# A change to a kernel

A Trainium2 kernel in raw Bass. Each change is traced through the code before it is run; then its result is given, and at the end why.

## The inputs

From the reference program:

~~~python
kernel_name = 'mk_macaron_d1_jaxref_r8_e040f0'
~~~

The reference program's inputs, by name, type and shape:

~~~text
L0_attn_batch: float32 [32, 256, 128]
L0_attn_W_qkv: float32 [128, 384]
L0_attn_u_qkv: float32 [384]
L0_attn_sigma_qkv: float32 [1]
L0_attn_W_proj: float32 [128, 128]
L0_attn_u_proj: float32 [128]
L0_attn_sigma_proj: float32 [1]
L0_ffn_waff: float32 [8, 128]
L0_ffn_W1: float32 [8, 128, 512]
L0_ffn_b1: float32 [8, 512]
L0_ffn_W2: float32 [8, 512, 128]
L0_ffn_b2: float32 [8, 128]
L0_ffn_affinity_threshold: float32 []
~~~

## The kernel

This version passes the check below. Parts that the changes do not touch are left out, as marked.

~~~python
import numpy as np
import concourse.bass as bass
from concourse import mybir
from contextlib import ExitStack
F32 = mybir.dt.float32
BF16 = mybir.dt.bfloat16
I32 = mybir.dt.int32
ALU = mybir.AluOpType
ACT = mybir.ActivationFunctionType
AX = mybir.AxisListType
P = 128
D = 128
E, F = 8, 512
FC = F // P
B, S = 32, 256
TPB = S // P
T = B * S
NT = T // P
G = E + 1
NS = NT + G - 1
U = 8
BANK = 512
NSX = NS + U
XW = D + 4
H, HD = 16, 8
HP = H // 2
NQ = 4
ROWS = 96
MAGIC = 1.5 * 2 ** 23
LN_EPS = 1e-5
TIE = -1e-37
def ds(start, n):
    return bass.ds(start, n)
class Mem:
    def __init__(self, nc, ctx):
        self.nc, self.ctx, self.sems = nc, ctx, []
        ctx.callback(self.clear)
    def clear(self):
        if self.sems:
            for n in range(min(self.sems), max(self.sems) + 1):
                if n in self.sems and n - 1 not in self.sems:
                    end = n
                    while end in self.sems:
                        end += 1
                    self.nc.gpsimd.sem_clear(range(n, end))
            self.nc.all_engine_barrier()
    def sb(self, name, shape, dt=F32):
        return self.ctx.enter_context(self.nc.sbuf_tensor(name, shape, dt))
    def ps(self, name, shape, dt=F32):
        size = int(np.prod(shape[1:]))
        whole = self.ctx.enter_context(self.nc.psum_tensor(name, [P, -(-size // BANK) * BANK], dt))
        out = whole[:, 0:size]
        return out if len(shape) == 2 else out.rearrange("p (a b) -> p a b", a=shape[1])
    def sem(self, name):
        sem = self.ctx.enter_context(self.nc.semaphore(name))
        self.sems.append(sem.num)
        return sem
class Steps:
    def __init__(self, engine, sem):
        self.engine, self.sem, self.n = engine, sem, 0
    def step(self, ins):
        self.n += 1
        ins.then_inc(self.sem, 1)
        self.engine.wait_ge(self.sem, self.n)
def preamble(nc, m, io, c):
    ctx = ExitStack()
    with ctx:
# ... lines 68 to 100 left out
        N_SMALL = 10
        parts = (slice(0, 3 * D), slice(3 * D, 4 * D))
        @blk.sync
        def _(sp):
            for dst, src in [
                (waff_n[:, :], io["waff"]),
                (b1_chunks[:, :], io["b1"].rearrange("e (c p) -> (e c) p", p=P)),
                (b2_rows[:, :], io["b2"]),
                (w_raw[:, parts[0]], io["wqkv"]),
                (w_raw[:, parts[1]], io["wproj"]),
                (u_row[:, parts[0]], io["uqkv"].partition_broadcast(P)),
                (u_row[:, parts[1]], io["uproj"].partition_broadcast(P)),
                (sig[:, 0:1], io["sqkv"].partition_broadcast(P)),
                (sig[:, 1:2], io["sproj"].partition_broadcast(P)),
                (c.thr[:, :], io["thr"].partition_broadcast(P)),
            ]:
                sp.dma_start(dst, src).then_inc(w_in, 16)
            sp.dma_start(c.w2[:, 0:E, :, :], io["w2"].rearrange("e (c p) d -> p e c d", p=P)).then_inc(w_ffn, 16)
            sp.dma_start(c.w1[:, 0:E, :], io["w1"].rearrange("e d f -> d e f")).then_inc(w_ffn, 16)
            sp.wait_ge(filled, 3)
            sp.wait_ge(const_split, 3)
            for r in range(3):
                sp.dma_start(c.cst[r:r + 1, :, :], const_parts[:, r, :].unsqueeze(1)).then_inc(parts_out, 16)
            sp.wait_ge(parts_out, 16 * 3)
            sp.wait_ge(w_ffn, 32)
        @blk.gpsimd
        def _(pool):
            g = nc.gpsimd
            for n, eye in enumerate((c.ident, c.identb)):
                g.memset(eye[:, :], 0.0).then_inc(made, 1)
                pool.wait_ge(made, n + 1)
                g.affine_select(out=eye[:, :], in_=eye[:, :], compare_op=ALU.not_equal, fill=1.0,
                                base=0, pattern=[[-1, P]], channel_multiplier=1).then_inc(early, 1)
            g.memset(pick[:, :, :], 0.0).then_inc(picked, 1)
            pool.wait_ge(picked, 1)
            g.affine_select(out=pick[:, :, :], in_=pick[:, :, :], compare_op=ALU.not_equal, fill=-1.0,
                            base=-ROWS, pattern=[[-1, 2], [-2, 3]], channel_multiplier=1).then_inc(picked, 1)
            g.memset(c.ones[:, :], 1.0).then_inc(early, 1)
            g.memset(half[:, :], 0.5).then_inc(early, 1)
            g.memset(mhalf[:, :], -0.5).then_inc(early, 1)
            g.iota(iota_i[:, :], pattern=[[1, P]], base=0, channel_multiplier=0).then_inc(ints, 1)
            g.iota(part_i[:, :], pattern=[[0, 1]], base=0, channel_multiplier=1).then_inc(ints, 1)
            g.iota(tile_i[:, :], pattern=[[1, NT]], base=1, channel_multiplier=0).then_inc(ints, 1)
            g.iota(down_i[:, :], pattern=[[-1, E]], base=E, channel_multiplier=0).then_inc(ints, 1)
            g.memset(c.onesb[:, :], 1.0).then_inc(made, 1)
            g.memset(c.tri[:, :], 1.0).then_inc(made, 1)
            g.memset(c.tie[:, :, :], 0.0).then_inc(made, 1)
            g.memset(c.mask[:, :, :], 0.0).then_inc(made, 1)
            g.memset(c.w1[:, E, :], 0.0).then_inc(made, 1)
            g.memset(c.w2[:, E, :, :], 0.0).then_inc(made, 1)
            pool.wait_ge(made, 8)
            g.affine_select(out=c.tri[:, :], in_=c.tri[:, :], compare_op=ALU.is_gt, fill=0.0,
                            base=0, pattern=[[1, P]], channel_multiplier=-1).then_inc(made, 1)
            g.affine_select(out=c.tie[:, :, :], in_=c.tie[:, :, :], compare_op=ALU.is_ge, fill=TIE,
                            base=0, pattern=[[-P, TPB], [1, S]], channel_multiplier=-1).then_inc(made, 1)
            g.affine_select(out=c.mask[:, :, :], in_=c.mask[:, :, :], compare_op=ALU.is_ge, fill=-3e38,
                            base=0, pattern=[[0, 4], [-1, P]], channel_multiplier=1).then_inc(made, 1)
            for k in range(NQ):
                g.memset(c.vp[k][:, :, :, HD + 1:32], 0.0).then_inc(blank, 1)
                g.memset(c.vp[k][:, :, :, HD:HD + 1], 1.0).then_inc(blank, 1)
            pool.wait_ge(early, 5)
            pool.wait_ge(powask, 1)
            g.tensor_tensor(c.wnorm[:, :], sq[:, :], half[:, :], ALU.pow).then_inc(pows, 1)
            for n in range(2):
                pool.wait_ge(powask, n + 2)
                g.tensor_tensor(col[:, 8 + 2 * n:10 + 2 * n], col[:, 4:6], mhalf[:, :], ALU.pow).then_inc(pows, 1)
        @blk.scalar
        def _(act):
            act.wait_ge(selected, 1)
            for k in range(NQ):
                nc.scalar.activation(c.kb[k][ROWS:P, :, :, :], sel[ROWS:P, :].unsqueeze(1).unsqueeze(3).to_broadcast([P - ROWS, HP, 2, S]),
                                     ACT.Copy).then_inc(minus, 1)
            act.wait_ge(b1_t, 1)
            act.wait_ge(filled, 3)
            nc.scalar.activation(gelu_b1[:, :].rearrange("p (e w) -> p e w", e=E)[:, :, 0:E * FC:E],
                                 pm[0][:, 0:E * FC].rearrange("p (e f) -> p e f", e=E), ACT.Gelu).then_inc(b1_g, 1)
            nc.scalar.activation(c.b1t[:, 0:E, :], pm[0][:, 0:E * FC].rearrange("p (e f) -> p e f", e=E), ACT.Copy).then_inc(b1_kept, 1)
        @blk.tensor
        def _(pe):
            pe.wait_ge(w_in, 16 * N_SMALL)
            pe.wait_ge(early, 5)
            nc.tensor.transpose(pm[0][:, 0:E * FC], b1_chunks[:, :], c.ident[0:E * FC, 0:E * FC]).then_inc(b1_t, 1)
            nc.tensor.transpose(pm[1][:, 0:E], waff_n[:, :], c.ident[0:E, 0:E]).then_inc(small_t, 1)
            pe.wait_ge(ask, 1)
            nc.tensor.matmul(pm[1][:, 16:16 + E], c.ones[:, :], sq[:, :], start=True, stop=True).then_inc(told, 1)
            pe.wait_ge(ask, 2)
            nc.tensor.matmul(pm[4][:, 0:2], c.ones[:, :], col[:, 2:4], start=True, stop=True).then_inc(told, 1)
            pe.wait_ge(ask, 3)
            for w in range(2):
                last = nc.tensor.matmul(pm[5][:, parts[w]], v_bc[w][:, :], w_raw[:, parts[w]], start=True, stop=True)
            last.then_inc(told, 1)
            pe.wait_ge(ask, 4)
            nc.tensor.matmul(pm[4][:, 0:2], c.ones[:, :], col[:, 2:4], start=True, stop=True).then_inc(told, 1)
            pe.wait_ge(b1_g, 1)
            pe.wait_ge(w_ffn, 32)
            for n in range(E * FC):
                last = nc.tensor.matmul(pm[2][0:E, 0:D], gelu_b1[:, n * E:(n + 1) * E], c.w2[:, n // FC, n % FC, :],
                                        start=(n == 0), stop=(n == E * FC - 1))
            last.then_inc(k_done, 1)
            pe.wait_ge(ask, 5)
            nc.tensor.matmul(pm[3][0:G, 0:D], c.ones[0:E, 0:G], b2_rows[:, :], start=True, stop=True).then_inc(told, 1)
        @blk.vector
        def _(dve):
            v = nc.vector
            s = Steps(dve, vstep)
            dve.wait_ge(picked, 2)
            v.tensor_reduce(sel[:, :], pick[:, :, :], axis=AX.X, op=ALU.add).then_inc(selected, 1)
            for k in range(NQ):
                v.memset(c.kb[k][0:ROWS, :, :, :].bitcast(F32), 0.0).then_inc(minus, 1)
                v.memset(c.qs[k][ROWS:P, :, :].bitcast(F32), 0.0).then_inc(minus, 1)
            v.memset(gelu_b1[:, :], 0.0).then_inc(filled, 1)
            v.memset(c.b1t[:, E, :], 0.0).then_inc(filled, 1)
            v.memset(c.cst[:, :, :], 0.0).then_inc(filled, 1)
            dve.wait_ge(ints, 4)
            for dst, src in ((c.iota[:, :], iota_i[:, :]), (c.part[:, :], part_i[:, :]),
                             (c.tile1[:, :], tile_i[:, :]), (c.down[:, :], down_i[:, :])):
                s.step(v.tensor_copy(dst, src))
            dve.wait_ge(w_in, 16 * N_SMALL)
            dve.wait_ge(small_t, 1)
            s.step(v.tensor_copy(c.waff_t[:, :], pm[1][:, 0:E]))
            v.tensor_tensor(sq[:, :], c.waff_t[:, :], c.waff_t[:, :], ALU.mult).then_inc(ask, 1)
            dve.wait_ge(told, 1)
            v.tensor_copy(sq[:, :], pm[1][:, 16:16 + E]).then_inc(powask, 1)
            dve.wait_ge(pows, 1)
            dve.wait_ge(early, 5)
            s.step(v.tensor_tensor(prod[:, :], w_raw[:, :], u_row[:, :], ALU.mult))
            for w in range(2):
                s.step(v.tensor_reduce(col[:, w:w + 1], prod[:, parts[w]], axis=AX.X, op=ALU.add))
            v.tensor_tensor(col[:, 2:4], col[:, 0:2], col[:, 0:2], ALU.mult).then_inc(ask, 1)
            dve.wait_ge(told, 2)
            v.tensor_copy(col[:, 4:6], pm[4][:, 0:2]).then_inc(powask, 1)
            dve.wait_ge(pows, 2)
            s.step(v.tensor_tensor(col[:, 0:2], col[:, 0:2], col[:, 8:10], ALU.mult))
            s.step(v.tensor_scalar(v_bc[0][:, :], c.ones[:, :], col[:, 0:1], None, ALU.mult))
            v.tensor_scalar(v_bc[1][:, :], c.ones[:, :], col[:, 1:2], None, ALU.mult).then_inc(ask, 1)
            dve.wait_ge(told, 3)
            s.step(v.tensor_copy(u2[:, :], pm[5][:, :]))
            s.step(v.tensor_tensor(prod[:, :], u2[:, :], u2[:, :], ALU.mult))
            s.step(v.tensor_reduce(col[:, 4:5], prod[:, parts[0]], axis=AX.X, op=ALU.add))
            v.tensor_reduce(col[:, 5:6], prod[:, parts[1]], axis=AX.X, op=ALU.add).then_inc(powask, 1)
            dve.wait_ge(powask, 3)
            s.step(v.tensor_tensor(prod[:, :], w_raw[:, :], u2[:, :], ALU.mult))
            for w in range(2):
                s.step(v.tensor_reduce(col[:, 6 + w:7 + w], prod[:, parts[w]], axis=AX.X, op=ALU.add))
            v.tensor_tensor(col[:, 2:4], col[:, 6:8], col[:, 0:2], ALU.mult).then_inc(ask, 1)
            dve.wait_ge(told, 4)
            dve.wait_ge(pows, 3)
            s.step(v.tensor_tensor(col[:, 12:14], pm[4][:, 0:2], col[:, 10:12], ALU.mult))
            s.step(v.reciprocal(col[:, 12:14], col[:, 12:14]))
            s.step(v.tensor_tensor(col[:, 14:16], col[:, 12:14], sig[:, :], ALU.mult))
            for i, out in enumerate((c.wq, c.wk)):
                s.step(v.tensor_scalar(out[:, :].rearrange("p (r d g) -> p r d g", r=2, d=HD),
                                       w_raw[:, i * D:(i + 1) * D].rearrange("p (g r d) -> p r d g", r=2, d=HD),
                                       col[:, 14:15], None, ALU.mult))
            s.step(v.tensor_scalar(c.wv[:, :], w_raw[:, 2 * D:3 * D], col[:, 14:15], None, ALU.mult))
            s.step(v.tensor_scalar(c.wproj[:, :], w_raw[:, parts[1]], col[:, 15:16], None, ALU.mult))
            dve.wait_ge(k_done, 1)
            s.step(v.memset(own_rows[:, :], 0.0))
            s.step(v.tensor_copy(own_rows[0:E, :], pm[2][0:E, 0:D]))
            v.tensor_tensor(b2_rows[:, :], b2_rows[:, :], own_rows[0:E, :], ALU.add).then_inc(ask, 1)
            dve.wait_ge(told, 5)
            s.step(v.tensor_tensor(const_rows[:, :], pm[3][0:G, 0:D], own_rows[:, :], ALU.subtract))
            for r in range(3):
                rows = const_rows if r == 0 else rest_rows
                s.step(v.tensor_copy(const_parts[:, r, :], rows[:, :]))
                v.tensor_tensor(rest_rows[:, :], rows[:, :], const_parts[:, r, :], ALU.subtract).then_inc(const_split, 1)
                dve.wait_ge(const_split, r + 1)
def token_stats(nc, m, io, c, x_dram):
    ctx = ExitStack()
    with ctx:
        t = Mem(nc, ctx)
        TS = 4
        NB = NT // TS
        NX = 4
        x_row = [t.sb(f"ts_x{k}", [P, TS, XW]) for k in range(NX)]
        bn = t.sb("ts_bn", [P, 2, TS, 6])
        vare = t.sb("ts_vare", [P, 2, TS, 2])
        powers = t.sb("ts_powers", [P, TS, 2])
        xn = [t.sb(f"ts_xn{k}", [P, TS, D]) for k in range(2)]
        xn_t = [t.sb(f"ts_xnt{k}", [P, TS * P]) for k in range(2)]
        p_t = [t.ps(f"ts_pt{k}", [P, TS * P]) for k in range(2)]
        p_n = [t.ps(f"ts_pn{k}", [P, TS, E]) for k in range(2)]
        x_in = [t.sem(f"ts_in{k}") for k in range(NX)]
        x_out = [t.sem(f"ts_out{k}") for k in range(NX)]
        pad, bn_done, mv_done, var_done, rstd, xnorm_done, xn_done, tr, tr_out, num, num_out = (
            t.sem(f"ts_{n}") for n in "pad bn mv var rstd xnorm xn tr tro num numo".split())
        passed = t.sem("ts_passed")
        blk = ctx.enter_context(nc.Block())
        x_v = x_dram.rearrange("(b k p) d -> p b k d", k=TS, p=P)
        row_v = io["rows"].rearrange("(b k p) w -> p b k w", k=TS, p=P)
        def wait(eng, s, n):
            if not isinstance(n, int) or n > 0:
                eng.wait_ge(s, n)
        def run(eng, step):
            for k in range(NX):
                step(k, k, k == 0, False)
            with eng.Fori(1, NB // NX - 1) as i:
                for k in range(NX):
                    step(i * NX + k, k, False, False)
            for k in range(NX):
                step(NB - NX + k, k, False, k == NX - 1)
        @blk.sync
        def _(sp):
            def load(b, k, first, last):
                if not isinstance(b, int) or b >= NX:
                    sp.wait_ge(x_out[k], (b - k) * (16 // NX))
                    sp.sem_inc(passed, 1)
                    sp.wait_ge(xn_done, (b - (NX - 1)) * TS)
                    sp.sem_inc(passed, 1)
                    sp.wait_ge(xnorm_done, b - (NX - 1))
                    sp.sem_inc(passed, 1)
                sp.dma_start(x_row[k][:, :, 0:D], x_v[:, ds(b, 1), :, :]).then_inc(x_in[k], 16)
            run(sp, load)
        @blk.gpsimd
        def _(pool):
            g = nc.gpsimd
            g.memset(powers[:, :, 0:1], -0.5).then_inc(pad, 1)
            g.memset(powers[:, :, 1:2], 0.5).then_inc(pad, 1)
            for k in range(NX):
                g.memset(x_row[k][:, :, D + 3:XW], 0.0).then_inc(pad, 1)
            pool.wait_ge(pad, NX + 2)
            def roots(b, k, first, last):
                pool.wait_ge(var_done, b + 1)
                g.tensor_tensor(x_row[k][:, :, D + 1:D + 3], vare[:, k % 2, :, :], powers[:, :, :], ALU.pow).then_inc(rstd, 1)
                pool.wait_ge(rstd, b + 1)
                g.tensor_tensor(c.xnorm[:, ds(b * TS, TS)], x_row[k][:, :, D + 1], x_row[k][:, :, D + 2], ALU.mult).then_inc(xnorm_done, 1)
            run(pool, roots)
        @blk.scalar
        def _(act):
            act.wait_ge(pad, NX + 2)
            def numbers(b, k):
                act.wait_ge(num, b + 1)
                nc.scalar.activation(c.num[:, ds(b * TS, TS), :], p_n[k % 2][:, :, :], ACT.Copy).then_inc(num_out, 1)
            def step(b, k, first, last):
                act.wait_ge(rstd, b + 1)
                act.dma_start(row_v[:, ds(b, 1), :, :], x_row[k][:, :, :]).then_inc(x_out[k], 16)
                act.wait_ge(tr, b * TS + TS)
                nc.scalar.activation(xn_t[k % 2][:, :], p_t[k % 2][:, :], ACT.Copy).then_inc(tr_out, 1)
                if not first:
                    numbers(b - 1, (k - 1) % NX)
                if last:
                    numbers(b, k)
            run(act, step)
            for k in range(NX):
                act.wait_ge(x_out[k], 16 * (NB // NX))
        @blk.vector
        def _(dve):
            v = nc.vector
            def stats(b, k):
                q = k % 2
                dve.wait_ge(x_in[k], b * (16 // NX) + (16 - k * (16 // NX)))
                for j in range(TS):
                    v.bn_stats(bn[:, q, j, :], x_row[k][:, j, 0:D]).then_inc(bn_done, 1)
                dve.wait_ge(bn_done, b * TS + TS)
                dve.sem_inc(passed, 1)
                for j in range(TS):
                    v.bn_aggr(x_row[k][:, j, D:D + 2], bn[:, q, j, :]).then_inc(mv_done, 1)
                dve.wait_ge(mv_done, b * TS + TS)
                v.tensor_copy(vare[:, q, :, 1], x_row[k][:, :, D + 1])
                v.tensor_scalar(vare[:, q, :, 0], x_row[k][:, :, D + 1], LN_EPS, None, ALU.add).then_inc(var_done, 1)
            def norm(b, k):
                dve.wait_ge(rstd, b + 1)
                wait(dve, tr, (b - 1) * TS)
                for j in range(TS):
                    v.tensor_scalar(xn[k % 2][:, j, :], x_row[k][:, j, 0:D], x_row[k][:, j, D:D + 1],
                                    x_row[k][:, j, D + 1:D + 2], ALU.subtract, ALU.mult).then_inc(xn_done, 1)
            def step(b, k, first, last):
                if first:
                    stats(b, k)
                if not last:
                    stats(b + 1, (k + 1) % NX)
                norm(b, k)
            run(dve, step)
        @blk.tensor
        def _(pe):
            def project(b, k):
                q = k % 2
                pe.wait_ge(tr_out, b + 1)
                wait(pe, num_out, b - 1)
                for j in range(TS):
                    last = nc.tensor.matmul(p_n[q][:, j, :], xn_t[q][:, j * P:(j + 1) * P], c.waff_t[:, :],
                                            start=True, stop=True)
                last.then_inc(num, 1)
            def step(b, k, first, last):
                q = k % 2
                for j in range(TS):
                    pe.wait_ge(xn_done, b * TS + (j + 1))
                    nc.tensor.transpose(p_t[q][:, j * P:(j + 1) * P], xn[q][:, j, :], c.ident[:, :]).then_inc(tr, 1)
                if not first:
                    project(b - 1, (k - 1) % NX)
                if last:
                    project(b, k)
            run(pe, step)
def consts(nc, m):
    class C:
        pass
    c = C()
    c.ident, c.ones = m.sb("ident", [P, P]), m.sb("ones", [P, P])
    c.identb, c.onesb, c.tri = (m.sb(n, [P, P], BF16) for n in ("identb", "onesb", "tri"))
    c.tie = m.sb("tie", [P, TPB, S])
    c.mask = m.sb("mask", [P, 4, P], BF16)
    c.iota, c.part, c.tile1, c.down = m.sb("iota", [P, P]), m.sb("part", [P, 1]), m.sb("tile1", [P, NT]), m.sb("down", [P, E])
    c.w1, c.w2 = m.sb("w1", [P, G, F]), m.sb("w2", [P, G, FC, D])
    c.b1t = m.sb("b1t", [P, G, FC])
    c.cst = m.sb("cst", [P, G, D], BF16)
    c.waff_t, c.wnorm, c.thr = m.sb("waff_t", [P, E]), m.sb("wnorm", [P, E]), m.sb("thr", [P, 1])
    c.wq, c.wk, c.wv, c.wproj = (m.sb(n, [P, D]) for n in ("wq", "wk", "wv", "wproj"))
    c.num, c.xnorm = m.sb("num", [P, NT, E]), m.sb("xnorm", [P, NT])
    c.qs = [m.sb(f"qs{k}", [P, HP, S], BF16) for k in range(NQ)]
    c.kb = [m.sb(f"kb{k}", [P, HP, 2, S], BF16) for k in range(NQ)]
    c.vp = [m.sb(f"vp{k}", [P, TPB, H, 32]) for k in range(NQ)]
    c.gidx, c.sidx = m.sb("gidx", [P, NSX], I32), m.sb("sidx", [P, NSX], I32)
    c.eid = m.sb("eid", [1, NSX], I32)
    return c
def route(nc, m, c, tag):
    ctx = ExitStack()
    with ctx:
        t = Mem(nc, ctx)
        def sb(name, shape, dt=F32):
            return t.sb(f"{tag}_{name}", shape, dt)
        def sem(name):
            return t.sem(f"{tag}_{name}")
        GT = G * NT
        den = sb("den", [P, NT, E])
        AHEAD = 2 * TPB
        both = sb("both", [P, NT + AHEAD, 2 * E])
        aff, hot = both[:, 0:NT, 0:E], both[:, 0:NT, E:2 * E]
        amax, wmax, weight = sb("amax", [P, NT]), sb("wmax", [P, NT]), sb("weight", [P, NT, E])
        cell = sb("cell", [P, 8])
        batch_s = [sb(f"batch{k}", [P, TPB, 2 * E]) for k in range(2)]
        batch_t = [sb(f"batcht{k}", [P, 2 * S]) for k in range(2)]
        beats = [sb(f"beats{k}", [P, S]) for k in range(2)]
        rank, kept = sb("rank", [P, NT]), sb("kept", [P, NT])
        taken = sb("taken", [P, G, NT], BF16)
        total, upto = sb("total", [P, GT]), sb("upto", [P, GT])
        one_row = sb("one_row", [P, GT])
        ends, count, tiles, tile_end, start, shift = (sb(n, [P, G]) for n in ("ends", "count", "tiles", "tend", "start", "shift"))
        place, slot, row, colp = sb("place", [P, GT]), sb("slot", [P, NT]), sb("row", [P, NT]), sb("colp", [P, NT])
        eid_f = [sb(f"eidf{k}", [P, NSX]) for k in range(2)]
        NR = 4
        at_p = [sb(f"atp{k}", [P, NR, P], BF16) for k in range(2)]
        at_s = [sb(f"ats{k}", [P, NR, NS], BF16) for k in range(2)]
        at_t = [sb(f"att{k}", [P, NR, 2, NS], BF16) for k in range(2)]
        zero = sb("zero", [P, 2 * NS], BF16)
        lo, src, gsrc, away = sb("lo", [P, NS]), sb("src", [P, NS]), sb("gsrc", [P, NS]), sb("away", [P, NS])
        ps_sum = t.ps(f"{tag}_ps_sum", [P, 1])
        ps_t = [t.ps(f"{tag}_ps_t{k}", [P, 2 * S]) for k in range(2)]
        ps_b = [t.ps(f"{tag}_ps_b{k}", [P, TPB, S]) for k in range(2)]
        ps_pre = [t.ps(f"{tag}_ps_pre{k}", [P, 512]) for k in range(2)]
        ps_inv = t.ps(f"{tag}_ps_inv", [P, 2 * NS])
        vs, made = sem("vs"), sem("made")
        sum_ask, sum_got, e_ask, e_got = sem("sum_ask"), sem("sum_got"), sem("e_ask"), sem("e_got")
        hot_done, cut, tr, tr_out, row_b, ranked = (sem(n) for n in ("hot", "cut", "tr", "tro", "rowb", "ranked"))
        taken_done, counted, copied = sem("taken_done"), sem("counted"), sem("copied")
        s_done, onehot, put, inv = (sem(n) for n in ("s_done", "onehot", "put", "inv"))
        blk = ctx.enter_context(nc.Block())
        ROW_CREDIT = 2
        HB = GT // 2
        @blk.gpsimd
        def _(pool):
            nc.gpsimd.memset(both[:, NT:NT + AHEAD, :], 0.0).then_inc(made, 1)
            for k in range(2):
                nc.gpsimd.memset(batch_t[k][:, :], 0.0).then_inc(made, 1)
            nc.gpsimd.memset(zero[:, :], 0.0).then_inc(made, 1)
            nc.gpsimd.memset(one_row[:, :], 1.0).then_inc(made, 1)
            nc.gpsimd.memset(c.gidx[:, NS:NSX], 0).then_inc(made, 1)
            nc.gpsimd.memset(c.sidx[:, NS:NSX], 0).then_inc(made, 1)
        @blk.scalar
        def _(act):
            act.wait_ge(e_ask, 1)
            nc.scalar.activation(cell[:, 2:3], cell[:, 1:2], ACT.Exp, scale=-1.0).then_inc(e_got, 1)
            act.wait_ge(hot_done, 1)
            act.wait_ge(made, 7)
            for b in range(2):
                nc.scalar.activation(batch_s[b][:, :, :], both[:, b * TPB:(b + 1) * TPB, :], ACT.Copy).then_inc(cut, 1)
            with act.Fori(0, B // 2) as i:
                for k in range(2):
                    b = i * 2 + k
                    act.wait_ge(tr, b * 4 + 4)
                    act.wait_ge(row_b, b + 1)
                    nc.scalar.activation(batch_t[k][0:E, :], ps_t[k][0:E, :], ACT.Copy).then_inc(tr_out, 1)
                    nc.scalar.activation(batch_s[k][:, :, :], both[:, ds(b * TPB + 2 * TPB, TPB), :], ACT.Copy).then_inc(cut, 1)
        @blk.tensor
        def _(pe):
            pe.wait_ge(sum_ask, 1)
            nc.tensor.matmul(ps_sum[:, :], c.ones[:, :], cell[:, 0:1], start=True, stop=True).then_inc(sum_got, 1)
            pe.sem_inc(row_b, ROW_CREDIT)
            def as_rows(b, k):
                pe.wait_ge(cut, b + 1)
                for w in range(2):
                    for j in range(TPB):
                        nc.tensor.transpose(ps_t[k][0:E, w * S + j * P:w * S + (j + 1) * P],
                                            batch_s[k][:, j, w * E:(w + 1) * E], c.ident[:, :]).then_inc(tr, 1)
            as_rows(0, 0)
            with pe.Fori(0, B // 2) as i:
                for k in range(2):
                    b = i * 2 + k
                    as_rows(b + 1, (k + 1) % 2)
                    pe.wait_ge(tr_out, b + 1)
                    pe.wait_ge(ranked, b * TPB + TPB)
                    for j in range(TPB):
                        last = nc.tensor.matmul(ps_b[k][:, j, :], batch_t[k][:, S + j * P:S + (j + 1) * P],
                                                batch_t[k][:, 0:S], start=True, stop=True)
                    last.then_inc(row_b, 1)
            pe.wait_ge(taken_done, 2)
            flat = taken[:, :, :].rearrange("p g t -> p (g t)")
            for h in range(2):
                nc.tensor.matmul(ps_pre[h][:, 0:HB], c.onesb[:, :], flat[:, h * HB:(h + 1) * HB], start=True, stop=True).then_inc(counted, 1)
            for h in range(2):
                pe.wait_ge(copied, h + 1)
                nc.tensor.matmul(ps_pre[h][:, 0:HB], c.tri[:, :], flat[:, h * HB:(h + 1) * HB], start=True, stop=True).then_inc(counted, 1)
            nc.tensor.matmul(ps_inv[:, :], zero[:, 0:P], zero[:, :], start=True, stop=False, skip_group_check=True)
            pe.sem_inc(put, 2 * NR)
            with pe.Fori(0, NT // NR // 2) as i:
                for k in range(2):
                    pe.wait_ge(onehot, i * 2 + (k + 1))
                    for r in range(NR):
                        nc.tensor.matmul(ps_inv[:, :], at_p[k][:, r, :], at_t[k][:, r, :, :].rearrange("p a s -> p (a s)"),
                                         start=False, stop=False, skip_group_check=True).then_inc(put, 1)
            nc.tensor.matmul(ps_inv[:, :], zero[:, 0:P], zero[:, :], start=False, stop=True, skip_group_check=True).then_inc(inv, 1)
        @blk.vector
        def _(dve):
            v = nc.vector
            s = Steps(dve, vs)
            def bc(col, shape, axis):
                return col.unsqueeze(axis).to_broadcast(shape)
            full = [P, NT, E]
            s.step(v.tensor_tensor(den[:, :, :], bc(c.xnorm[:, :], full, 2), bc(c.wnorm[:, :], full, 1), ALU.mult))
            s.step(v.tensor_scalar(den[:, :, :], den[:, :, :], float(D) ** 0.5, 1e-9, ALU.mult, ALU.add))
            s.step(v.reciprocal(den[:, :, :], den[:, :, :]))
            s.step(v.tensor_tensor(aff, c.num[:, :, :], den[:, :, :], ALU.mult))
            v.tensor_reduce(cell[:, 0:1], aff, axis=AX.XY, op=ALU.add).then_inc(sum_ask, 1)
            s.step(v.tensor_reduce(amax[:, :], aff, axis=AX.X, op=ALU.max))
            s.step(v.tensor_tensor(weight[:, :, :], aff, bc(amax[:, :], full, 2), ALU.is_equal))
            s.step(v.tensor_tensor(weight[:, :, :], weight[:, :, :], bc(c.down[:, :], full, 1), ALU.mult))
            s.step(v.tensor_reduce(wmax[:, :], weight[:, :, :], axis=AX.X, op=ALU.max))
            v.tensor_tensor(hot, weight[:, :, :], bc(wmax[:, :], full, 2), ALU.is_equal).then_inc(hot_done, 1)
            dve.wait_ge(sum_got, 1)
            v.scalar_tensor_tensor(cell[:, 1:2], ps_sum[:, :], 1.0 / (T * E), c.thr[:, :], ALU.mult, ALU.subtract).then_inc(e_ask, 1)
            dve.wait_ge(e_got, 1)
            s.step(v.tensor_scalar(cell[:, 3:4], cell[:, 2:3], 1.0, None, ALU.add))
            s.step(v.reciprocal(cell[:, 4:5], cell[:, 3:4]))
            s.step(v.tensor_scalar(cell[:, 5:6], cell[:, 4:5], float(S), 4.0, ALU.mult, ALU.max))
            dve.sem_inc(ranked, 2 * TPB)
            with dve.Fori(0, B // 2) as i:
                for k in range(2):
                    b = i * 2 + k
                    dve.wait_ge(row_b, b + (1 + ROW_CREDIT))
                    for j in range(TPB):
                        dve.wait_ge(ranked, b * TPB + (j + 2 * TPB - 1))
                        v.scalar_tensor_tensor(beats[j][:, :], ps_b[k][:, j, :], amax[:, ds(b * TPB + j, 1)],
                                               c.tie[:, j, :], ALU.subtract, ALU.is_gt,
                                               accum_out=rank[:, ds(b * TPB + j, 1)]).then_inc(ranked, 1)
            dve.wait_ge(ranked, NT + 2 * TPB)
# ... lines 555 to 564 left out
            s.step(v.tensor_copy(count[:, :], ends[:, :]))
            s.step(v.tensor_tensor(count[:, 1:G], ends[:, 1:G], ends[:, 0:G - 1], ALU.subtract))
            s.step(v.tensor_scalar(tiles[:, :], count[:, :], 1.0 / P, (P - 1) / P - 0.49609375, ALU.mult, ALU.add))
            s.step(v.tensor_scalar(tiles[:, :], tiles[:, :], MAGIC, None, ALU.add))
            s.step(v.tensor_scalar(tiles[:, :], tiles[:, :], MAGIC, None, ALU.subtract))
            s.step(v.tensor_tensor_scan(tile_end[:, :], one_row[:, 0:G], tiles[:, :], 0.0, ALU.mult, ALU.add))
            s.step(v.tensor_tensor(start[:, :], tile_end[:, :], tiles[:, :], ALU.subtract))
            s.step(v.tensor_tensor(shift[:, :], count[:, :], ends[:, :], ALU.subtract))
            s.step(v.scalar_tensor_tensor(shift[:, :], start[:, :], float(P), shift[:, :], ALU.mult, ALU.add))
            grid = "p (g t) -> p g t"
            s.step(v.tensor_tensor(upto[:, :], upto[:, :], total[:, :], ALU.subtract))
            s.step(v.tensor_tensor(upto[:, :].rearrange(grid, g=G), upto[:, :].rearrange(grid, g=G),
                                   bc(shift[:, :], [P, G, NT], 2), ALU.add))
# ... lines 578 to 583 left out
            s.step(v.tensor_scalar(row[:, :], row[:, :], MAGIC, None, ALU.add))
            s.step(v.tensor_scalar(row[:, :], row[:, :], MAGIC, None, ALU.subtract))
            s.step(v.scalar_tensor_tensor(colp[:, :], row[:, :], float(-P), slot[:, :], ALU.mult, ALU.add))
            grid = [P, NR, NS]
# ... lines 588 to 612 left out
def experts(nc, m, io, c, tag, y_dram):
    ctx = ExitStack()
    with ctx:
        t = Mem(nc, ctx)
        def sem(name):
            return t.sem(f"{tag}_{name}")
        NU = NS // 2
        NR, NN, NX, NB = 8, 8, 3, 4
        NORM, TURN, FETCH, BEND = 4, 3, 4, 3
        IDS = 8
        x_row = [t.sb(f"{tag}_x{k}", [P, 2, XW]) for k in range(NR)]
        y_row = [t.sb(f"{tag}_y{k}", [P, 2, D]) for k in range(NR)]
        xn = [t.sb(f"{tag}_xn{k}", [P, D]) for k in range(NN)]
        xn_t = [t.sb(f"{tag}_xnt{k}", [P, 2, P]) for k in range(NX)]
        hid_t = [t.sb(f"{tag}_ht{k}", [P, FC, P]) for k in range(NB)]
        w1_own = [t.sb(f"{tag}_w1own{k}", [P, F]) for k in range(NB)]
# ... lines 629 to 632 left out
        y_out = [sem(f"yout{k}") for k in range(NR)]
        xn_done, x_tr, x_tr_out, up, gelu, down, y_done, w1_done = (
            sem(n) for n in ("xn", "xtr", "xtro", "up", "gelu", "down", "y", "w1"))
        blk = ctx.enter_context(nc.Block())
        rows = io["rows"]
        def wait(eng, s, n):
            if n > 0:
                eng.wait_ge(s, n)
        def experts_of(eng, j):
            n = min(IDS, NS - j)
            _, e = nc.values_load_multi_w_load_instructions(
                c.eid[0:1, j:j + n], engines=[eng.engine], min_val=0, max_val=E,
                skip_runtime_bounds_check_because="an id counts the experts, of E, that end at or before its tile: 0 to E")
            return e
        @blk.gpsimd
        def _(pool):
            def gather(j):
                s = (j // 2) % NR
                pool.indirect_dma_start(x_row[s][:, j % 2, :], None, rows,
                                        bass.IndirectOffsetOnAxis(ap=c.gidx[:, j:j + 1], axis=0)).then_inc(x_in[s], 16)
            for j in range(2 * NR):
                gather(j)
            for j in range(NS):
                s = (j // 2) % NR
                if j % 2 == 0:
                    pool.wait_ge(y_done, j // 2 + 1)
                pool.indirect_dma_start(y_dram, bass.IndirectOffsetOnAxis(ap=c.sidx[:, j:j + 1], axis=0),
                                        y_row[s][:, j % 2, :], None, bounds_check=T - 1, oob_is_err=False).then_inc(y_out[s], 16)
                if j + 2 * NR < NS:
                    gather(j + 2 * NR)
        @blk.sync
        def _(sp):
            for k in range(NR):
                sp.wait_ge(y_out[k], 32 * len(range(k, NU, NR)))
        @blk.scalar
        def _(act):
            a = nc.scalar
            def turn_x(i):
                act.wait_ge(x_tr, 2 * i + 2)
                wait(act, up, 2 * (i - NX) + 2)
                a.activation(xn_t[i % NX][:, :, :], ps_x[i % 2], ACT.Copy).then_inc(x_tr_out, 1)
            def bend(j, e):
                act.wait_ge(up, j + 1)
                wait(act, down, j - NB + 1)
                for f in range(FC):
                    last = a.activation(hid_t[j % NB][:, f, :], ps_h[j % NB][:, f, :], ACT.Gelu,
                                        bias=c.b1t[:, ds(e, 1), f])
                last.then_inc(gelu, 1)
            for i in range(-TURN, NU):
                if i + TURN < NU:
                    turn_x(i + TURN)
                for j in (2 * i + BEND, 2 * i + 1 + BEND):
                    if 0 <= j < NS:
                        if j % IDS == 0:
                            e = experts_of(act, j)
                        bend(j, e[j % IDS])
        @blk.tensor
        def _(pe):
            te = nc.tensor
            def turn_x(i):
                wait(pe, x_tr_out, i - 1)
                for j in (2 * i, 2 * i + 1):
                    pe.wait_ge(xn_done, j + 1)
                    te.transpose(ps_x[i % 2][:, j % 2, :], xn[j % NN][:, :], c.ident[:, :]).then_inc(x_tr, 1)
            def expand(j):
                pe.wait_ge(x_tr_out, j // 2 + 1)
                pe.wait_ge(w1_done, j + 1)
                wait(pe, gelu, j - NB + 1)
                for f in range(FC):
                    last = te.matmul(ps_h[j % NB][:, f, :], w1_own[j % NB][:, f * P:(f + 1) * P], xn_t[(j // 2) % NX][:, j % 2, :],
                                     start=True, stop=True, skip_group_check=True)
                last.then_inc(up, 1)
            def contract(j, e):
                out = ps_y[(j // 2) % 2][:, j % 2, :]
                pe.wait_ge(gelu, j + 1)
                wait(pe, y_done, j // 2 - 1)
                te.matmul(out, c.onesb[:, :], c.cst[:, ds(e, 1), :].rearrange("p a d -> p (a d)"), start=True, stop=False)
                for f in range(FC):
                    last = te.matmul(out, hid_t[j % NB][:, f, :], c.w2[:, ds(e, 1), f, :].rearrange("p a d -> p (a d)"),
                                     start=False, stop=(f == FC - 1))
                last.then_inc(down, 1)
            for i in range(-TURN, NU):
                if i + TURN < NU:
                    turn_x(i + TURN)
                for j in (2 * i, 2 * i + 1):
                    if 0 <= j + BEND < NS:
                        expand(j + BEND)
                    if j >= 0:
                        if j % IDS == 0:
                            e = experts_of(pe, j)
                        contract(j, e[j % IDS])
        @blk.vector
        def _(dve):
            v = nc.vector
            def norm(j):
                s = (j // 2) % NR
                if j % 2 == 0:
                    dve.wait_ge(x_in[s], 32 * (j // 2 // NR + 1))
                wait(dve, x_tr, j - NN + 1)
                x = x_row[s]
                v.tensor_scalar(xn[j % NN][:, :], x[:, j % 2, 0:D], x[:, j % 2, D:D + 1], x[:, j % 2, D + 1:D + 2],
                                ALU.subtract, ALU.mult).then_inc(xn_done, 1)
            def fetch(j, e):
                wait(dve, up, j - NB + 1)
                v.tensor_copy(w1_own[j % NB][:, :], c.w1[:, ds(e, 1), :].rearrange("p a f -> p (a f)")).then_inc(w1_done, 1)
            def finish(i):
                s = i % NR
                dve.wait_ge(down, 2 * i + 2)
                wait(dve, y_out[s], 32 * (i // NR))
                v.scalar_tensor_tensor(y_row[s][:, :, :], ps_y[i % 2], 0.5, x_row[s][:, :, 0:D], ALU.mult, ALU.add).then_inc(y_done, 1)
            for i in range(-NORM, NU):
                for j in (2 * i, 2 * i + 1):
                    if j + 2 * NORM < NS:
                        norm(j + 2 * NORM)
                    if 0 <= j + FETCH < NS:
                        if (j + FETCH) % IDS == 0:
                            e = experts_of(dve, j + FETCH)
                        fetch(j + FETCH, e[(j + FETCH) % IDS])
                if i >= 0:
                    finish(i)
def attention(nc, m, io, c, x_dram):
    ctx = ExitStack()
    with ctx:
# ... lines 756 to 759 left out
        PER_CG = 4
        NP = 12
        RING = 12
        LAG = 4
        QUERY_TILES = [[(1, 7)], [(1, 8)], [(1, 9)], [(1, 10)], [(1, 11)], [(2, 0)],
                       [(2, 1)], [(2, 2)], [(2, 3)], [(2, 4)], [(2, 5)], [(2, 6)]]
        SCALE = HD ** -0.5
        xa, xr, x2 = two("xa", [P, TPB, D + 2]), two("xr", [P, TPB, D]), two("x2", [P, TPB, XW])
        bn, vare = two("bn", [P, TPB, 6]), two("vare", [P, TPB])
        bn2, vare2 = two("bn2", [P, TPB, 6]), two("vare2", [P, TPB, 2])
        xn, xt = two("xn", [P, TPB, D]), two("xt", [P, S])
        xn2, x2t = two("xn2", [P, TPB, D]), two("x2t", [P, S])
        part, rest = two("part", [P, 6, S], BF16), two("rest", [P, 2 * S])
# ... lines 773 to 783 left out
        qkd = [nc.dram_tensor(f"at_qkd{k}", (6 * P, S), BF16, kind="Internal").ap() for k in range(2)]
        xa_in, xr_in, row_out = ([sem(f"{n}{k}") for k in range(2)] for n in ("xa_in", "xr_in", "row_out"))
        qk_in, m_in = ([sem(f"{n}{k}") for k in range(NQ)] for n in ("qk_in", "m_in"))
        part_out = [sem(f"part_out{k}") for k in range(2)]
        (zeroed, mv1, bnd1, var1, rstd1, xn_done, xt_tr, xt_out, qk_mm, a_done, r_done, b_done, part_done,
         v_mm, v_out, pre_done, maxed, cuts, mp_done, mt_tr, mt_out, main_done, exped, masked, pv_done, ot_out,
         otr, rd, on_done, ont_tr, ont_out, proj_mm, x2_done, bnd2, mv2, var2, rstd2, xn2_done, x2t_tr, x2t_out, num_mm,
         num_out) = (sem(n) for n in (
             "zeroed mv1 bnd1 var1 rstd1 xn_done xt_tr xt_out qk_mm a_done r_done b_done part_done "
             "v_mm v_out pre_done maxed cuts mp_done mt_tr mt_out main_done exped masked pv_done ot_out "
             "otr rd on_done ont_tr ont_out proj_mm x2_done bnd2 mv2 var2 rstd2 xn2_done x2t_tr x2t_out num_mm "
             "num_out").split())
        xnorm_done = sem("xnorm")
        passed = sem("passed")
        NZ = 2 + 3
        blk = ctx.enter_context(nc.Block())
        x_v = x_dram.rearrange("(b k p) d -> p b k d", k=TPB, p=P)
        row_v = io["rows"].rearrange("(b k p) w -> p b k w", k=TPB, p=P)
        def wait(eng, s, n, most=None):
            if isinstance(n, int):
                n = n if most is None else min(n, most)
                if n <= 0:
                    return
            eng.wait_ge(s, n)
        def dma_count(b, slots, each=1):
            return lambda k: b * (16 * each // slots) + (16 * each - (k % slots) * (16 * each // slots))
        def turns(turn):
            for b in range(-4, NQ):
                turn(b, b % NQ, lambda o, b=b: 0 <= b + o < B)
            yield
            for b in range(B - NQ, B + 2):
                turn(b, b % NQ, lambda o, b=b: 0 <= b + o < B)
            yield
        def run(eng, turn):
            emit = turns(turn)
            next(emit)
            with eng.Fori(1, B // NQ - 1) as i:
                for k in range(NQ):
                    turn(i * NQ + k, k, lambda o: True)
            next(emit)
        @blk.sync
        def _(sp):
            sp.wait_ge(zeroed, NZ)
            def turn(b, k, has):
                if has(4):
                    wait(sp, xn_done, (b + 3) * TPB)
                    sp.dma_start(xa[k % 2][:, :, 0:D], x_v[:, ds(b + 4, 1), :, :]).then_inc(xa_in[k % 2], 16)
                if has(0):
                    wait(sp, x2_done, b - 1)
                    sp.dma_start(xr[k % 2][:, :, :], x_v[:, ds(b, 1), :, :]).then_inc(xr_in[k % 2], 16)
                if has(3):
                    n, q, h = b + 3, (k + 3) % NQ, (k + 1) % 2
                    wait(sp, part_done, n + 1)
                    sp.sem_inc(passed, 1)
                    wait(sp, main_done, (n - NQ + 1) * NP)
                    sp.sem_inc(passed, 1)
                    wait(sp, qk_in[(q + 2) % NQ], dma_count(n - 2, NQ, 12)(q + 2))
                    for r in range(2):
                        sp.dma_start(qkd[h][6 * 64 * r:6 * 64 * (r + 1), :].rearrange("(t w) n -> w t n", t=6),
                                     part[h][64 * r:64 * r + 64, :, :]).then_inc(part_out[h], 16)
                    wait(sp, part_out[h], dma_count(n, 2, 2)(h))
                    src = qkd[h].rearrange("(a g) n -> a g n", g=HP)
                    for r in range(2):
                        for row, size in ((0, 24), (24, 16), (40, 8)):
                            to, k0 = 48 * r + row, 48 * (r + 1) - size
                            sp.dma_start(kb[q][to:to + size, :, r, :], src[k0:k0 + size, :, :]).then_inc(qk_in[q], 16)
                if has(-2):
                    wait(sp, rstd2, b - 1)
                    sp.dma_start(row_v[:, ds(b - 2, 1), :, :], x2[k % 2][:, :, :]).then_inc(row_out[k % 2], 16)
            run(sp, turn)
            for k in range(2):
                sp.wait_ge(row_out[k], 16 * (B // 2))
        @blk.gpsimd
        def _(pool):
            g = nc.gpsimd
            g.memset(mhalf[:, :], -0.5).then_inc(zeroed, 1)
            g.memset(powers[:, :, 0:1], -0.5).then_inc(zeroed, 1)
            g.memset(powers[:, :, 1:2], 0.5).then_inc(zeroed, 1)
            for k in range(2):
                g.memset(x2[k][:, :, D + 3:XW], 0.0).then_inc(zeroed, 1)
            def turn(b, k, has):
                for u in range(NP):
                    if has(0):
                        wait(pool, exped, b * NP + (u + 1))
                        pool.sem_inc(passed, 1)
                        n = 4 if u % 3 == 2 else 2
                        tile = pt[u % RING][:, :].rearrange("p (h q) -> p h q", h=n)[:, :, 0:P]
                        g.affine_select(out=tile, in_=tile, compare_op=ALU.is_ge, fill=0.0, base=0,
                                        pattern=[[0, n], [1, P]], channel_multiplier=-1).then_inc(masked, 1)
                    if u == 1 and has(-2):
                        n, q = b - 2, k % 2
                        wait(pool, var2, n + 1)
                        g.tensor_tensor(x2[q][:, :, D + 1:D + 3], vare2[q][:, :, :], powers[:, :, :], ALU.pow).then_inc(rstd2, 1)
                        wait(pool, rstd2, n + 1)
                        g.tensor_tensor(c.xnorm[:, ds(n * TPB, TPB)], x2[q][:, :, D + 1], x2[q][:, :, D + 2], ALU.mult).then_inc(xnorm_done, 1)
                    if u == 5 and has(3):
                        q = (k + 1) % 2
                        wait(pool, b_done, b + 4)
                        g.tensor_tensor(part[q][:, 2:4, :], rest[q][:, :].rearrange("p (a n) -> p a n", a=2), part[q][:, 1:5:3, :],
                                        ALU.subtract).then_inc(part_done, 1)
                    if u == 5 and has(1):
                        n, q = b + 1, (k + 1) % 2
                        wait(pool, maxed, (n + 1) * NP)
                        pool.sem_inc(passed, 1)
                        flat = mx[q][:, :, :, :].rearrange("p j r g -> p j (r g)")
                        g.tensor_copy(mp[q][:, :, 0, :], flat).then_inc(cuts, 1)
                        wait(pool, cuts, n * 3 + 1)
                        g.tensor_tensor(nr[q][:, :, :], flat, mp[q][:, :, 0, :], ALU.subtract).then_inc(cuts, 1)
                        wait(pool, cuts, n * 3 + 2)
                        pool.sem_inc(passed, 1)
                        g.tensor_copy(mp[q][:, :, 1, :], nr[q][:, :, :]).then_inc(cuts, 1)
                        wait(pool, cuts, n * 3 + 3)
                        g.tensor_tensor(mp[q][:, :, 2, :], nr[q][:, :, :], mp[q][:, :, 1, :], ALU.subtract).then_inc(mp_done, 1)
                    if u == 8 and has(4):
                        wait(pool, var1, b + 5)
                        g.tensor_tensor(xa[k % 2][:, :, D + 1], vare[k % 2][:, :], mhalf[:, :], ALU.pow).then_inc(rstd1, 1)
            run(pool, turn)
# ... lines 901 to 960 left out
        def _(pe):
            te = nc.tensor
            def turn(b, k, has):
# ... lines 964 to 1011 left out
                def small(u):
                    if u == 0 and has(3):
                        wait(pe, xn_done, (b + 4) * TPB)
                        wait(pe, mt_out, b + 1)
                        if isinstance(b, int):
                            wait(pe, v_out, b + 3)
                        for j in range(TPB):
                            te.transpose(mi[0][:, j * P:(j + 1) * P], xn[(k + 1) % 2][:, j, :], c.ident[:, :]).then_inc(xt_tr, 1)
                    if u == 3 and has(-2):
                        wait(pe, xn2_done, (b - 1) * TPB)
# ... lines 1022 to 1027 left out
                    if u == 6 and has(-2):
                        wait(pe, x2t_out, b - 1)
                        wait(pe, v_out, b + 4, B)
                        pe.sem_inc(passed, 1)
                        for j in range(TPB):
                            last = te.matmul(mi[0][:, j * E:(j + 1) * E], x2t[k % 2][:, j * P:(j + 1) * P], c.waff_t[:, :],
# ... lines 1034 to 1060 left out
                    if u == 8 and has(1):
                        wait(pe, mp_done, b + 2)
                        wait(pe, v_out, b + 4, B)
                        wait(pe, num_out, b - 1)
                        pe.sem_inc(passed, 1)
                        for j in range(TPB):
                            last = te.transpose(mi[0].bitcast(BF16)[0:3 * H, j * P:(j + 1) * P],
# ... lines 1068 to 1082 left out
        def _(dve):
            v = nc.vector
            def spread(x, bns, bnd):
                for j in range(TPB):
                    v.bn_stats(bns[:, j, :], x[:, j, 0:D]).then_inc(bnd, 1)
            def statistics(n, x, bns, var, bnd, mv, done, keep):
                for j in range(TPB):
                    wait(dve, bnd, n * TPB + (j + 1))
                    dve.sem_inc(passed, 1)
                    v.bn_aggr(x[:, j, D:D + 2], bns[:, j, :]).then_inc(mv, 1)
                wait(dve, mv, n * TPB + TPB)
                if keep:
                    v.tensor_copy(var[:, :, 1], x[:, :, D + 1])
                v.tensor_scalar(var[:, :, 0] if keep else var[:, :], x[:, :, D + 1], LN_EPS, None, ALU.add).then_inc(done, 1)
            def normalise(out, x, done):
                for j in range(TPB):
                    v.tensor_scalar(out[:, j, :], x[:, j, 0:D], x[:, j, D:D + 1], x[:, j, D + 1:D + 2],
                                    ALU.subtract, ALU.mult).then_inc(done, 1)
            def turn(b, k, has):
                for u in range(NP):
# ... lines 1103 to 1121 left out
                    if u == 3 and has(3):
# ... lines 1123 to 1125 left out
                        v.tensor_tensor(rest[h][:, :].rearrange("p (a n) -> p a n", a=2), mi[0].rearrange("p (a n) -> p a n", a=2), part[h][:, 0:6:5, :],
                                        ALU.subtract).then_inc(r_done, 1)
                    if u == 5 and has(-1):
                        q = (k - 1) % 2
# ... lines 1130 to 1141 left out
                    if u == 10 and has(4):
                        wait(dve, rstd1, b + 5)
                        wait(dve, xt_tr, (b + 3) * TPB)
                        normalise(xn[k % 2], xa[k % 2], xn_done)
                    if u == 9 and has(-1):
                        q = (k - 1) % 2
# ... lines 1148 to 1157 left out
def macaron(nc, io, out):
    ctx = ExitStack()
    with ctx:
        m = Mem(nc, ctx)
        c = consts(nc, m)
        io["rows"] = nc.dram_tensor("rows", (T, XW), F32, kind="Internal").ap()
        x1 = nc.dram_tensor("x1", (T, D), F32, kind="Internal").ap()
# ... lines 1165 to 1171 left out
_INS = {
# ... lines 1173 to 1186 left out
def kernel(**inputs):
# ... lines 1188 to 1191 left out
    for short, (name, shape) in _INS.items():
        a = np.ascontiguousarray(inputs[name]).reshape(shape)
        arrays[f"in_{short}_dram"] = a
        io[short] = nc.dram_tensor(f"in_{short}_dram", shape, mybir.dt.from_np(a.dtype), kind="ExternalInput").ap()
    out = nc.dram_tensor("out_0_dram", (T, D), F32, kind="ExternalOutput").ap()
# ... lines 1197 to 1200 left out
~~~

## The check

Each version is built for the chip and then run in the instruction-level simulator with its race detector on. The run must end, and the outputs must be finite and agree with the reference within bounds. A version can fail by a data race, a semaphore race, a deadlock, NaN or inf, wrong values, a read of memory that it has not written, or a refusal by the build. The simulator fills memory that was never written with NaN and refuses most reads of bytes that still belong to an earlier tile. The race detector takes semaphore waits and drains, with what follows from them, as order. Queue order serves between TensorE's matmuls and transposes, except in the row-tile case below; on another engine it does not order a compute instruction's write after an earlier compute instruction's read, whatever the distance. It also counts as data races, when nothing orders them, two engines on one PSUM bank and 32-partition quadrant, reads included; two matmuls from different row tiles of one tiling mode into one bank and quadrant; and two Pool instructions in which different Q7 cores both read or both write the same 16 partitions, the cores being counted from each operand's start partition. A wait on an engine's compute instruction covers its earlier compute instructions. Most reads of SBUF or PSUM bytes last written under another tensor's name are refused, padding included.

## Change 1, to the kernel above

~~~diff
--- before.py
+++ after.py
@@ -323,6 +323,12 @@
                 pool.wait_ge(var_done, b + 1)
                 g.tensor_tensor(x_row[k][:, :, D + 1:D + 3], vare[:, k % 2, :, :], powers[:, :, :], ALU.pow).then_inc(rstd, 1)
                 pool.wait_ge(rstd, b + 1)
+                pool.sem_inc(passed, 1)
+                wait(pool, tr, (b - 1) * TS)
+                pool.sem_inc(passed, 1)
+                for j in range(TS):
+                    g.tensor_scalar(xn[k % 2][:, j, :], x_row[k][:, j, 0:D], x_row[k][:, j, D:D + 1],
+                                    x_row[k][:, j, D + 1:D + 2], ALU.subtract, ALU.mult).then_inc(xn_done, 1)
                 g.tensor_tensor(c.xnorm[:, ds(b * TS, TS)], x_row[k][:, :, D + 1], x_row[k][:, :, D + 2], ALU.mult).then_inc(xnorm_done, 1)
             run(pool, roots)
         @blk.scalar
@@ -355,21 +361,13 @@
                 dve.sem_inc(passed, 1)
                 for j in range(TS):
                     v.bn_aggr(x_row[k][:, j, D:D + 2], bn[:, q, j, :]).then_inc(mv_done, 1)
+                wait(dve, rstd, b - 1)
+                dve.sem_inc(passed, 1)
                 dve.wait_ge(mv_done, b * TS + TS)
                 v.tensor_copy(vare[:, q, :, 1], x_row[k][:, :, D + 1])
                 v.tensor_scalar(vare[:, q, :, 0], x_row[k][:, :, D + 1], LN_EPS, None, ALU.add).then_inc(var_done, 1)
-            def norm(b, k):
-                dve.wait_ge(rstd, b + 1)
-                wait(dve, tr, (b - 1) * TS)
-                for j in range(TS):
-                    v.tensor_scalar(xn[k % 2][:, j, :], x_row[k][:, j, 0:D], x_row[k][:, j, D:D + 1],
-                                    x_row[k][:, j, D + 1:D + 2], ALU.subtract, ALU.mult).then_inc(xn_done, 1)
             def step(b, k, first, last):
-                if first:
-                    stats(b, k)
-                if not last:
-                    stats(b + 1, (k + 1) % NX)
-                norm(b, k)
+                stats(b, k)
             run(dve, step)
         @blk.tensor
         def _(pe):
~~~

### Trace

1. The diff, hunk by hunk.
 - Hunk 1 (Pool, `roots`): after `pool.wait_ge(rstd, b + 1)` come a `passed` increment, `wait(pool, tr, (b - 1) * TS)`, another `passed` increment, and four `g.tensor_scalar` writing `xn[k % 2][:, j, :]` from `x_row[k]`, each raising `xn_done`. The `c.xnorm` product now follows them.
 - Hunk 2a (DVE, `stats`): `wait(dve, rstd, b - 1)` and a `passed` increment go between the `bn_aggr` loop and the `mv_done` wait.
 - Hunk 2b (DVE): `norm` goes, with its waits on `rstd` and `tr`. `step` becomes `stats(b, k)` only, so the one-batch lead goes too.
 No tile, bank or semaphore is created.

2. Constants: NT = 64, TS = 4, NB = 16, NX = 4. `run` gives b = 0..3 as integers, then `Fori(1, 3)`, that is i = 1, 2 with b = 4..11, then b = 12..15. In all of them b % 4 = k, so k % 2 is b % 2.

3. Does `stats(b, k)` still run once per batch with the right load count? Formerly `first` ran stats(0), each trip ran b+1, and the last ran none: 16 calls. Now there are 16 calls, b = 0..15. The wait is `b * 4 + (16 - k * 4)`: b=0 gives 16; b=5, k=1 gives 20+12 = 32; b=15, k=3 gives 60+4 = 64. These are full multiples of 16, one per load into slot k, and load b+4 into that slot cannot be issued before batch b is consumed. The counts agree.

4. Hunk 1, inputs. Are the bytes read by the new Pool instructions written and ordered? Columns 0:D come from the load; DVE waited on `x_in[k]`. Column D comes from `bn_aggr`; DVE waited `mv_done >= b*4+4` before the instruction that raises `var_done`, and Pool waits `var_done >= b+1`. Column D+1 is rewritten by Pool's own `pow`, and `pool.wait_ge(rstd, b + 1)` stands between. The Trainium skill's GPSIMD page warns that consecutive Pool instructions are no barrier between Q7 cores; here the wait exists, and every operand starts at partition 0, so each core keeps its own 16 partitions. This closes at the `rstd` wait.

5. Hunk 1, output. Is `xn[k % 2]` free when Pool writes it? Its last reader is the transpose of batch b-2. `wait(pool, tr, (b - 1) * TS)`: b=0 and b=1 give -4 and 0, skipped, and both buffers are fresh. b=2 waits for 4, the transposes of batch 0. b=5 waits for 16, batches 0..3. b=15 waits for 56, batches 0..13. The last transpose of batch b-2 is number (b-1)*4 exactly. The write after the older Pool write to the same buffer is ordered as well, since the transpose waited on `xn_done`. No gap remains.

6. Are four `xn_done` increments per batch still read correctly? PE waits `b * TS + (j + 1)`; Pool raises 1, 2, 3, 4 in queue order for b=0 and 61..64 for b=15. Only Pool increments it now, so no second engine can meet the wait. SP waits `(b - 3) * TS`: at b=4 that is 4, batch 0 complete; at b=15 it is 48, batches 0..11.

7. Did the load lose an ordering because `xn_done` moved from DVE to Pool? Load b overwrites columns 0:D of slot k, read by `bn_stats` of b-4 on DVE and by Pool's normalisation of b-4. The latter is covered directly. For the former, Pool raised `xn_done` for b-4 only after `var_done >= b-3`, and DVE raised that after waiting `bn_done`. The outgoing row DMA is covered by `x_out[k] >= (b-k)*4`: b=4 gives 16, b=15 gives 48. So the load is ordered after all three.

8. Columns D..D+2 of a reused slot: `bn_aggr` of b on DVE overwrites what Pool read for b-4, both as pointer scalars and in the `c.xnorm` product. DVE has waited for load b, which waited `xn_done >= (b-3)*4` and `xnorm_done >= b-3`. For b=4 those are 4 and 1, the batch 0 counts. Pool's `pow` of b follows through `var_done`. Moving the product after the normalisation changes only its time; its operands stay. Ordered.

9. Hunk 2a: with `norm` gone from DVE, what protects `vare[:, q]`? Batch b rewrites what `pow` of b-2 read. The new `wait(dve, rstd, b - 1)`: b=2 waits 1, `pow` of batch 0; b=3 waits 2; b=15 waits 14, batch 13. It stands ahead of both `vare` writes. For b=0 and 1 there is no earlier reader. Had the removed `rstd` wait had no successor, this would have been a race; the new line closes it exactly.

10. `bn[:, q]`: `bn_stats` of b overwrites what `bn_aggr` of b-2 read. DVE waited `mv_done >= (b-2)*4+4` inside stats(b-2). The `mv_done` wait survives after the inserted lines, and still precedes the reads of column D+1. The first `vare` write (`tensor_copy`) has no increment of its own but sits before the `tensor_scalar` that raises `var_done`; a wait on an engine's compute instruction covers its earlier compute instructions.

11. Could the changed waits form a cycle? DVE at b needs load b and `pow` of b-2. Load b needs Pool finished with b-4 and the row DMA of b-4. Pool at b needs DVE at b and transposes of b-2. PE's transposes of b-2 need Pool's `xn` of b-2 and, by queue position, `project(b-4)`. That asks for `tr_out >= b-3`, ACT's copy of b-4, and `num_out` of b-6. ACT at b-4 needs `rstd` of b-4, its transposes, and `num` of b-5. Every edge goes to the same batch earlier in the chain or to a lower batch. At the tail b=15: Pool waits `tr >= 56`, PE reaches those with `xn_done <= 56`, then transposes 57..64 follow, and `last` drains both projections. No cycle appears.

12. ACT and PE orders not in the diff: does the ACT row DMA read a column that Pool writes? It waits `rstd >= b+1` and then only reads; the new Pool instructions write `xn`, not `x_row`. The PSUM tiles `p_t` and `p_n` gain no accessor, so bank order is as it was.

13. Semaphore `passed`: is a shared increment a hazard? Pool joins SP and DVE in raising it, and no printed line of `token_stats` waits on it, so no wait can be met by a mixed increment. It is cleared by `Mem.clear`, registered before the Block is entered and therefore run after the Block closes. Increments are 36 + 32 + 32 = 100.

14. Legality: `g.tensor_scalar` takes an fp32 [128, 128] SBUF input, two fp32 [128, 1] SBUF pointer scalars and an SBUF output. GpSimd cannot touch PSUM, and none is used. The Trainium skill does not list `tensor_scalar` under the Pool operations, though elementwise work there is described as slower, not barred; the arithmetic is subtract then multiply in fp32 as before. Addresses are static and 4-byte aligned. A small uncertainty stays on the builder's acceptance. The `tr` wait with a register `b` has the form the removed DVE wait had, now lowered on Pool beside its other expressions.

15. Weighing: no fault was found. The riskiest new access is DVE's rewrite of `vare[:, q]` without the old `norm` wait, closed by `wait(dve, rstd, b - 1)`; next is Pool's write of `xn[k % 2]`, closed by `wait(pool, tr, (b - 1) * TS)`. The forecast is that the version passes, with leftover doubt about the Pool instruction form.

Verdict before the run: it passes the check (chance of passing: 89 in 100).

### Result

The version passed the check.

## Why change 1 passed

A near version failed with a data race:

~~~text
RaceCondition: Single-core race (core 0)
WRITE(ts_vare) without proper synchronization with prior op READ(ts_vare) which is Pool instruction #45, but this WRITE is only synchronized with Pool instructions through #38.
Prior Instruction I-433 :  PL TensorTensor wait:S[ts_var]>=1 out=[dt.float32@ts_x0_set+129:[[528, 128], [132, 4], [1, 2]]] in=[dt.float32@ts_vare_set:[[16, 128], [1, 8]], dt.float32@ts_powers_set:[[8, 128], [1, 8]]] op=AluOpType.pow  update:S[ts_rstd]++1
Current Instruction I-805 : DVE TensorCopy wait:S[ts_mv]>=12 out=[dt.float32@ts_vare_set+1:[[16, 128], [2, 4]]] in=[dt.float32@ts_x2_set+129:[[528, 128], [132, 4]]] 
~~~

From that version to this one:

~~~diff
--- before.py
+++ after.py
@@ -362,4 +362,6 @@
                 for j in range(TS):
                     v.bn_aggr(x_row[k][:, j, D:D + 2], bn[:, q, j, :]).then_inc(mv_done, 1)
+                wait(dve, rstd, b - 1)
+                dve.sem_inc(passed, 1)
                 dve.wait_ge(mv_done, b * TS + TS)
                 v.tensor_copy(vare[:, q, :, 1], x_row[k][:, :, D + 1])
~~~

The riskiest place is DVE's rewrite of `vare[:, q]`. `q = k % 2` gives two slots, so `stats` of batch b writes the slot that Pool's `pow` of batch b-2 reads. The removed `norm` used to protect it: `norm(b - 2)` ran before `stats(b)` and began with `dve.wait_ge(rstd, b + 1)`, which for that batch is `rstd >= b - 1`. With `norm` moved to Pool, only `wait(dve, rstd, b - 1)` gives that order.

The near version lacks exactly this line and its `passed` increment. Its message names the pair. I-433 is the Pool `pow` writing into `ts_x0` and reading `ts_vare`: batch 0. I-805 is the DVE `tensor_copy` from `ts_x2`, waiting `ts_mv` at 12: batch 2, slot 0 again. At b=2 the added line waits for `rstd >= 1`, the increment of that `pow`. The load of batch 2 cannot help: it carries no Pool wait, and from batch 4 on the load's waits reach only batch b-4.

The deciding rule is the check's, and the message agrees: a write needs a semaphore order after an earlier read on another engine. The other moved buffer, `xn`, keeps its guard through `wait(pool, tr, (b - 1) * TS)`.

The trace in hindsight. The forecast was right. Step 9 decided it, naming the lost `norm` wait and the new `rstd` line with the right counts: 1 at b=2, 14 at b=15. Steps 5, 6, 7 and 8 also recount correctly: `tr` 56 at b=15, `xn_done` 48 for the last load, and 4 and 1 at b=4. The 100 `passed` increments of step 13 are 36 from SP, 32 from Pool and 32 from DVE. The pass settles the doubt left in step 14: the builder accepts the Pool `tensor_scalar` with two pointer scalars, and the `tr` wait with a register count works on Pool. No step rested on left-out lines. Behaviour on a chip: not run.

To carry over. When work moves from one engine to another, list every wait that leaves with it and ask which later write on the old engine relied on it; here a double-buffered `vare` needed the `rstd` wait restored, at the count of the batch two earlier.
